# A change to a kernel

A Trainium2 kernel in raw Bass. Each change is traced through the code before it is run; then its result is given, and at the end why.

## The kernel

This version passes the check below. Parts that the changes do not touch are left out, as marked.

~~~python
import concourse.bass as bass
from concourse import mybir
from contextlib import ExitStack
F32 = mybir.dt.float32
I32 = mybir.dt.int32
ALU = mybir.AluOpType
ACT = mybir.ActivationFunctionType
AX = mybir.AxisListType
P = 128
N_TOK = 2048
D = 512
KD = D // P
TILES = N_TOK // P
GROUP = 512
GROUPS = N_TOK // GROUP
# ... lines 16 to 22 left out
DH = D // HEADS
BATCH = 2
T = N_TOK // BATCH
TB = T // P
SCALE = DH ** -0.5
NEG = -1.0e30
# ... lines 29 to 35 left out
    def sem(name):
        taken.append(nc.alloc_semaphore(name))
        return taken[-1]
    return sem
def load_tokens(nc, x_in, x_res, ident):
    x_loaded = [nc.alloc_semaphore(f"x_loaded{q}") for q in range(4)]
    tiles = TILES // len(x_loaded)
    with ExitStack() as ctx:
# ... lines 44 to 51 left out
        def _(pool):
            pool.memset(ident[:, :], 0.0).then_inc(ident_zeroed, 1)
            pool.wait_ge(ident_zeroed, 1)
            pool.affine_select(out=ident[:, :], in_=ident[:, :], compare_op=ALU.not_equal, fill=1.0,
# ... lines 56 to 65 left out
def layernorm_transposed(nc, name, x_res, x_hi, x_lo, ident, weights, x_loaded=None, rows_out=None, addends=None):
# ... lines 67 to 70 left out
    with ExitStack() as ctx:
        sb = lambda n, s: ctx.enter_context(nc.sbuf_tensor(f"{name}_{n}", s, F32))
        XB = 4 if rows_out is not None else 2
        stats, mv, xn = sb("stats", [P, TILES, 6]), sb("mv", [P, TILES, 2]), sb("xn", [P, XB, D])
        second = sb("second", [P, TILES, D]) if addends is not None else None
        var_eps, std, rstd = sb("var_eps", [P, TILES]), sb("std", [P, TILES]), sb("rstd", [P, TILES])
        stage = [sb(f"stage{b}", [P, width]) for b in range(2)]
        ps = [ctx.enter_context(nc.psum_tensor(f"{name}_tps{b}", [P, KD, P], F32)) for b in range(2)]
        sem = semaphores(ctx, nc)
# ... lines 80 to 94 left out
        def _(sp):
            if addends is not None:
                for q in range(Q):
                    for dst, src in zip((x_res, second), addends):
                        sp.dma_start(dst[:, quarter(q), :], src[:N_TOK, :].rearrange("(n p) d -> p n d", p=P)[:, quarter(q), :]).then_inc(parts_loaded[q], 16)
# ... lines 100 to 116 left out
        def _(dve):
            dve.sem_inc(lo_done, 2)
            def tile_stats(i):
                if x_loaded is not None and i % QT == 0:
                    dve.wait_ge(x_loaded[i // QT], 16)
                if addends is not None and i % QT == 0:
                    dve.wait_ge(parts_loaded[i // QT], 32)
                    nc.vector.tensor_tensor(x_res[:, quarter(i // QT), :], x_res[:, quarter(i // QT), :], second[:, quarter(i // QT), :], ALU.add).then_inc(parts_added, 1)
# ... lines 125 to 132 left out
            def low_part(i):
                dve.wait_ge(hi_done, i + 1)
                toks = slice(i * P, (i + 1) * P)
                nc.vector.tensor_tensor(x_lo[:, :, toks], ps[i % 2][:, :, :], x_hi[:, :, toks].bitcast(F32), ALU.subtract).then_inc(lo_done, 1)
# ... lines 137 to 159 left out
        def _(act):
# ... lines 161 to 165 left out
            for i in range(TILES):
                act.wait_ge(transposed, i + 1)
                nc.scalar.copy(x_hi[:, :, i * P:(i + 1) * P], ps[i % 2][:, :, :]).then_inc(hi_done, 1)
# ... lines 169 to 174 left out
        def _(pe):
            with pe.Fori(0, TILES // XB) as turn:
                for b in range(XB):
# ... lines 178 to 180 left out
                    for k in range(KD):
                        last = nc.tensor.transpose(ps[b % 2][:, k, :], xn[:, b, k * P:(k + 1) * P], ident[:, :])
# ... lines 183 to 204 left out
def project_qkv(nc, x_hi, x_lo, w_hi, w_lo, b_qk, b_v, qk, v_rows):
    MT = 2 * D // P
    HT = P // DH
    PS = 4
    BUFS = 3
    STEPS = [(g, m) for g in range(GROUPS) for m in range(MT)]
    V_EVERY = len(STEPS) // TILES
    with ExitStack() as ctx:
        sb = lambda n, s, dt=F32: ctx.enter_context(nc.sbuf_tensor(n, s, dt))
        bias, bias_v = sb("b_qk_sb", [P, MT]), sb("b_v_sb", [P, D])
        hi, lo = sb("qk_hi", [P, BUFS, GROUP], F32R), sb("qk_lo", [P, BUFS, GROUP], F32R)
        ps = [ctx.enter_context(nc.psum_tensor(f"qk_ps{i}", [P, GROUP], F32)) for i in range(PS)]
        ps_v = [ctx.enter_context(nc.psum_tensor(f"v_ps{i}", [P, D], F32)) for i in range(2)]
        sem = nc.alloc_semaphore
# ... lines 219 to 227 left out
        def _(pe):
            for n, (g, m) in enumerate(STEPS):
# ... lines 230 to 233 left out
                for i, (k, a, x) in enumerate(terms):
                    last = nc.tensor.matmul(ps[n % PS][:, :], a[:, k, m * P:(m + 1) * P], x[:, k, toks], start=(i == 0), stop=(i == 3 * KD - 1))
# ... lines 236 to 245 left out
        def _(act):
            act.wait_ge(bias_loaded, 32)
            for n, (_, m) in enumerate(STEPS):
                act.wait_ge(product, n + 1)
                if n >= BUFS:
                    act.wait_ge(hi_stored[n % BUFS], n // BUFS * 16)
                    act.wait_ge(lo_done, n - BUFS + 1)
                nc.scalar.activation(hi[:, n % BUFS, :], ps[n % PS][:, :], ACT.Identity, bias=bias[:, m:m + 1]).then_inc(hi_done, 1)
        @block.vector
        def _(dve):
            for n, (_, m) in enumerate(STEPS):
                dve.wait_ge(hi_done, n + 1)
                if n >= BUFS:
                    dve.wait_ge(lo_stored[n % BUFS], n // BUFS * 16)
                nc.vector.scalar_tensor_tensor(lo[:, n % BUFS, :], ps[n % PS][:, :], bias[:, m:m + 1],
                                               hi[:, n % BUFS, :].bitcast(F32), ALU.add, ALU.subtract).then_inc(lo_done, 1)
                if n % V_EVERY == V_EVERY - 1:
                    t = n // V_EVERY
                    dve.wait_ge(v_product, t + 1)
                    nc.vector.tensor_tensor(v_rows[:, t, :], ps_v[t % 2][:, :], bias_v[:, :], ALU.add).then_inc(v_added, 1)
        @block.sync
        def _(sp):
            sp.dma_start(bias[:, :], b_qk).then_inc(bias_loaded, 16)
            sp.dma_start(bias_v[:, :], b_v.partition_broadcast(P)).then_inc(bias_loaded, 16)
            for n in range(len(STEPS)):
                sp.wait_ge(hi_done, n + 1)
                sp.dma_start(home(n, 0), hi[:, n % BUFS, :].bitcast(F32)).then_inc(hi_stored[n % BUFS], 16)
            for b in range(BUFS):
                sp.wait_ge(hi_stored[b], 16 * len(range(b, len(STEPS), BUFS)))
        @block.gpsimd
        def _(pool):
            for n in range(len(STEPS)):
                pool.wait_ge(lo_done, n + 1)
                pool.dma_start(home(n, 1), lo[:, n % BUFS, :].bitcast(F32)).then_inc(lo_stored[n % BUFS], 16)
            for b in range(BUFS):
                pool.wait_ge(lo_stored[b], 16 * len(range(b, len(STEPS), BUFS)))
def attend(nc, qk, v_rows, yT, all_sums, w_raw, w_split):
    E = 2
    BODIES = HEADS // E
    HALF = T // 2
    HB = TB // 2
    CHUNKS = [(s, max(s * P, t0), t0 + HALF - max(s * P, t0)) for t0 in range(0, T, HALF) for s in range((t0 + HALF) // P)]
    LOWER = [(a, tb, 0, (tb + 1) * P) for a in range(BATCH) for tb in reversed(range(HB))]
    UPPER = [(a, tb, c, min(HALF, (tb + 1) * P - c)) for a in range(BATCH) for tb in reversed(range(HB, TB)) for c in range(0, T, HALF)]
    ROWS = LOWER + UPPER
    NCH = len(CHUNKS)
    N_LOW = len(LOWER)
    PER_UNIT = BATCH * NCH
    RING = 3
    VW = DH + 1
    COL = 64
    K_QK = 3 * DH
    GU, DN = W_GU, W_RAW - W_GU
    CONSTS = 12 + 3 * E
    assert len(ROWS) == PER_UNIT and NCH == 12 and N_LOW == 8 and EXPERTS == 2 * HEADS
    with ExitStack() as ctx:
        sb = lambda n, s, dt=F32: ctx.enter_context(nc.sbuf_tensor(n, s, dt))
        q_st, k_st = [sb(f"q_st{b}", [P, BATCH, T], F32R) for b in range(E)], [sb(f"k_st{b}", [P, BATCH, T], F32R) for b in range(E)]
# ... lines 304 to 313 stand in the diff
        pb = lambda n, w: ctx.enter_context(nc.psum_tensor(n, [P, w], F32))
        ps_r, ps_c = [pb(f"ps_r{b}", HALF) for b in range(2)], [pb(f"ps_c{a}", HALF) for a in range(BATCH)]
# ... lines 316 to 323 stand in the diff
        gu_split, dn_split = sem("e_gu_split"), sem("e_dn_split")
        block = ctx.enter_context(nc.Block())
        unit = lambda it, e: it * E + e
        after = lambda it, e: (it, e + 1) if e + 1 < E else (it + 1, 0)
        before = lambda it, e: (it, e - 1) if e > 0 else (it - 1, E - 1)
        @block.gpsimd
        def _(pool):
            for t, value in ((mask, 0.0), (mask_T, 0.0), (ident, 0.0), (y_st, 1.0)):
                pool.memset(t[:, :], value).then_inc(consts, 1)
            for b in range(E):
# ... lines 334 to 340 stand in the diff
            pool.affine_select(out=ident[:, :], in_=ident[:, :], compare_op=ALU.not_equal, fill=1.0,
                               base=0, pattern=[[-1, P]], channel_multiplier=1).then_inc(consts, 1)
            pool.wait_ge(consts, CONSTS)
            start = lambda it, e: isinstance(it, int) and it == 0 and e == 0
            def load_gu(p, x):
                pool.dma_start(raw_gu[x][:, :], w_raw[bass.ds(p, 1), :, :GU].rearrange("e p c -> p (e c)")).then_inc(gu_loaded[x], 16)
            def load_dn(p, x):
                pool.dma_start(raw_dn[x][:, :], w_raw[bass.ds(p, 1), :, GU:].rearrange("e p c -> p (e c)")).then_inc(dn_loaded[x], 16)
            def take_v(it, e):
                u = unit(it, e)
                if not (isinstance(it, int) and it == 0):
                    pool.wait_ge(pv_done, (u - 1) * PER_UNIT + BATCH * RING)
                    pool.sem_inc(turns_begun, 1)
                nc.gpsimd.tensor_copy(v_pair[e][:, :, :DH], v_rows[:, :, bass.ds(u * DH, DH)]).then_inc(v_ready, 1)
            def split_gate_up(it, e, x, final):
                u = unit(it, e)
                p = u * 2 + x
                hi = gu_parts[x][:, :GU]
                pool.wait_ge(gu_loaded[x], u * 16 + 16)
                pool.sem_inc(turns_begun, 1)
                if not start(it, e):
                    pool.wait_ge(gu_stored[x], u * 16)
                    pool.sem_inc(turns_begun, 1)
                nc.gpsimd.tensor_copy(hi, raw_gu[x][:, :]).then_inc(gu_split, 1)
                pool.wait_ge(gu_split, p * 2 + 1)
                pool.sem_inc(turns_begun, 1)
                nc.gpsimd.tensor_tensor(gu_parts[x][:, GU:], raw_gu[x][:, :], hi.bitcast(F32), ALU.subtract).then_inc(gu_split, 1)
                pool.wait_ge(gu_split, p * 2 + 2)
                pool.sem_inc(turns_begun, 1)
                pool.dma_start(w_split[bass.ds(p, 1), :, :2 * GU].rearrange("e p c -> p (e c)"), gu_parts[x][:, :].bitcast(F32)).then_inc(gu_stored[x], 16)
                if not final:
                    load_gu(p + 2, x)
            def split_down(it, e, x, final):
                u = unit(it, e)
                p = u * 2 + x
                hi, lo, rest = dn_parts[:, :D], dn_parts[:, D:2 * D], dn_parts[:, 2 * D:]
                pool.wait_ge(dn_loaded[x], u * 16 + 16)
                pool.sem_inc(turns_begun, 1)
                if not (start(it, e) and x == 0):
                    pool.wait_ge(dn_stored, p * 16)
                    pool.sem_inc(turns_begun, 1)
                nc.gpsimd.tensor_copy(rest, raw_dn[x][:, D:]).then_inc(dn_split, 1)
                nc.gpsimd.tensor_copy(hi, raw_dn[x][:, :D]).then_inc(dn_split, 1)
                pool.wait_ge(dn_split, p * 4 + 2)
                pool.sem_inc(turns_begun, 1)
                nc.gpsimd.tensor_tensor(lo, raw_dn[x][:, :D], hi.bitcast(F32), ALU.subtract).then_inc(dn_split, 1)
                pool.wait_ge(dn_split, p * 4 + 3)
                pool.sem_inc(turns_begun, 1)
                nc.gpsimd.tensor_tensor(rest[REST_E:, :], raw_dn[x][REST_E:, D:], rest[REST_E:, :].bitcast(F32), ALU.subtract).then_inc(dn_split, 1)
                pool.wait_ge(dn_split, p * 4 + 4)
                pool.sem_inc(turns_begun, 1)
                pool.dma_start(w_split[bass.ds(p, 1), :, 2 * GU:].rearrange("e p c -> p (e c)"), dn_parts[:, :].bitcast(F32)).then_inc(dn_stored, 16)
                if not final:
                    load_dn(p + 2, x)
            def body(it, final):
                for e in range(E):
# ... lines 397 to 401 left out
                load_gu(x, x)
                load_dn(x, x)
            body(0, False)
            with pool.Fori(1, BODIES - 1) as it:
                body(it, False)
            body(BODIES - 1, True)
            for x in range(2):
                pool.wait_ge(gu_stored[x], 16 * HEADS)
            pool.wait_ge(dn_stored, 16 * EXPERTS)
        @block.sync
        def _(sp):
            part = lambda n, u, i, j, half: qk[n][bass.ds(u, 1), i:j, :, :].rearrange("h a d (b t) -> (h a d) b t", b=BATCH)[:, :, half * HALF:(half + 1) * HALF]
            def load_q(it, e, half, loaded):
                for row, i, j in ((0, 0, 2), (2, 0, 1)):
                    sp.dma_start(q_st[e][row * DH:(row + j - i) * DH, :, half * HALF:(half + 1) * HALF].bitcast(F32), part("q", unit(it, e), i, j, half)).then_inc(loaded, 16)
            def load_k(it, e, half, loaded):
                for row, i, j in ((0, 0, 1), (1, 0, 2)):
                    sp.dma_start(k_st[e][row * DH:(row + j - i) * DH, :, half * HALF:(half + 1) * HALF].bitcast(F32), part("k", unit(it, e), i, j, half)).then_inc(loaded, 16)
            def after_column(it, e, j):
                sp.wait_ge(cols_done, unit(it, e) * PER_UNIT + (j + 1) * BATCH)
                sp.sem_inc(loads_begun, 1)
            def store(it, e):
                u = unit(it, e)
                sp.wait_ge(y_done, u * 2 + 4)
                sp.sem_inc(loads_begun, 1)
                for a in range(BATCH):
                    toks = slice(a * T, (a + 1) * T)
                    sp.dma_start(yT[bass.ds(u, 1), :, toks].rearrange("h d t -> (h d) t"), y_st[a * COL:a * COL + DH, :]).then_inc(y_stored, 16)
                    sp.dma_start(all_sums[bass.ds(u, 1), toks], y_st[a * COL + DH:a * COL + DH + 1, :]).then_inc(y_stored, 16)
            def body(it, final):
                for e in range(E):
                    if not final:
                        after_column(it, e, 3)
                        load_q(it + 1, e, 0, low_loaded[e])
                        after_column(it, e, 7)
                        load_k(it + 1, e, 0, low_loaded[e])
                        after_column(it, e, NCH - 1)
                        load_q(it + 1, e, 1, up_loaded[e])
                        load_k(it + 1, e, 1, up_loaded[e])
                    store(it, e)
            sp.sem_inc(y_stored, 64)
            for e in range(E):
                for half, loaded in ((0, low_loaded[e]), (1, up_loaded[e])):
                    load_q(0, e, half, loaded)
                    load_k(0, e, half, loaded)
            with sp.Fori(0, BODIES - 1) as it:
                body(it, False)
            body(BODIES - 1, True)
            sp.wait_ge(y_stored, 64 * (HEADS + 1))
        @block.tensor
        def _(pe):
            pe.sem_inc(pv_done, BATCH * RING)
            def rows(it, e, n):
                a, tb, c, w = ROWS[n]
                ps = ps_r[n % 2]
                if n == 0:
                    pe.wait_ge(low_loaded[e], (it + 1) * 64)
# ... lines 459 to 469 stand in the diff
                if not (isinstance(it, int) and it == 0 and e == 0):
                    pe.wait_ge(shift_ready, u * 4)
                for a in range(BATCH):
                    for t in range(HB):
                        last = nc.tensor.matmul(ps_t[:, a * HALF + t * P:a * HALF + (t + 1) * P], max_cols[:, a, t, :], ident_r[:, :], start=True, stop=True)
                last.then_inc(turned, 1)
            def turn_upper(it, e):
                u = unit(it, e)
                pe.wait_ge(parts_done, u * 4 + 4)
                pe.wait_ge(shift_ready, u * 4 + 2)
                for a in range(BATCH):
                    for t in range(HB):
                        last = nc.tensor.matmul(ps_t[:, a * HALF + t * P:a * HALF + (t + 1) * P], max_cols[:, a, t, :], ident_r[:, :], start=True, stop=True)
                last.then_inc(turned, 1)
            def columns(it, e, j, a):
                u = unit(it, e)
                s, t0, width = CHUNKS[j]
                if j in (0, 4) and a == 0:
                    pe.wait_ge(shift_ready, u * 4 + 2 + j // 2)
                pe.wait_ge(exp_done, u * PER_UNIT + j * BATCH + a + 1)
                diagonal = t0 == s * P
                last = nc.tensor.matmul(ps_c[a][:, :width], k_st[e][:, a, s * P:(s + 1) * P], q_st[e][:, a, t0:t0 + width], start=True, stop=not diagonal)
                if diagonal:
                    last = nc.tensor.matmul(ps_c[a][:, :P], ident_bf[:, :], mask_T[:, :], start=False, stop=True)
                last.then_inc(cols_done, 1)
            def output(it, e, j, a):
                u = unit(it, e)
                s, t0, width = CHUNKS[j]
                if j == 0 and a == 0:
                    pe.wait_ge(v_ready, u + 1)
                if j in (0, 4) and a == 0:
                    pe.wait_ge(y_done, u * 2 + 1 + j // 4)
                pe.wait_ge(exp_done, u * PER_UNIT + j * BATCH + a + 1 + BATCH)
                nc.tensor.matmul(ps_y[a * COL:a * COL + VW, t0:t0 + width], v_pair[e][:, a * TB + s, :], probs[a][j % RING][:, :width],
                                 start=(s == 0), stop=(t0 + width == (s + 1) * P)).then_inc(pv_done, 1)
            def outputs(it, e, first):
                for j in (first, first + 1):
                    for a in range(BATCH):
                        output(it, e, j, a)
            def body(it, first, final):
                for e in range(E):
                    more = not (final and e == E - 1)
                    for j in range(NCH):
                        for a in range(BATCH):
                            columns(it, e, j, a)
                            if more:
                                rows(*after(it, e), j * BATCH + a)
                        if j == 0 and not (first and e == 0):
                            outputs(*before(it, e), NCH - 2)
                        if j >= 2 and j % 2 == 0:
                            outputs(it, e, j - 2)
                        if j == 1:
                            turn_upper(it, e)
                        if more and j == 7:
                            turn_lower(*after(it, e))
            pe.wait_ge(consts, CONSTS)
            for n in range(PER_UNIT):
                rows(0, 0, n)
                if n == PER_UNIT // 2:
                    turn_lower(0, 0)
            body(0, True, False)
            with pe.Fori(1, BODIES - 1) as it:
                body(it, False, False)
            body(BODIES - 1, False, True)
            outputs(BODIES - 1, E - 1, NCH - 2)
        @block.scalar
        def _(act):
            act.sem_inc(exp_done, BATCH)
            act.wait_ge(consts, CONSTS)
            def shift(it, e, half):
                u = unit(it, e)
                act.wait_ge(turned, u * 2 + half + 1)
                for a in range(BATCH):
                    nc.scalar.copy(q_st[e][K_QK:, a, half * HALF:(half + 1) * HALF], ps_t[K_QK:, a * HALF:(a + 1) * HALF]).then_inc(shift_ready, 1)
            def body(it, final):
                act.wait_ge(warmed, it + 1)
                nc.scalar.activation(warm[:, :], ident[:, 0:1], ACT.Exp).then_inc(warmed, 1)
                for e in range(E):
                    for j, (_, _, width) in enumerate(CHUNKS):
                        for a in range(BATCH):
                            n = unit(it, e) * PER_UNIT + j * BATCH + a
                            act.wait_ge(pv_done, n + 1)
                            act.wait_ge(cols_done, n + 1)
                            nc.scalar.activation(probs[a][j % RING][:, :width], ps_c[a][:, :width], ACT.Exp, scale=SCALE).then_inc(exp_done, 1)
                        if j == 2:
                            shift(it, e, 1)
                        if j == 8 and not (final and e == E - 1):
                            shift(*after(it, e), 0)
            act.sem_inc(warmed, 1)
            shift(0, 0, 0)
            with act.Fori(0, BODIES - 1) as it:
                body(it, False)
            body(BODIES - 1, True)
        @block.vector
        def _(dve):
            dve.wait_ge(consts, 8 + E)
            nc.vector.tensor_copy(ident_bf[:, :], ident[:, :]).then_inc(consts, 1)
            nc.vector.tensor_copy(ident_r[:, :], ident[:, :]).then_inc(consts, 1)
            nc.vector.tensor_copy(max_cols[:, :, :, :].rearrange("p a b t -> p (a b t)"), raw_gu[0][:, :T]).then_inc(consts, 1)
            nc.vector.memset(ps_y[:, :], 0.0).then_inc(consts, 1)
            for b in range(E):
                for a in range(BATCH):
                    nc.vector.tensor_copy(k_st[b][K_QK:, a, :], y_st[K_QK:, :]).then_inc(consts, 1)
            dve.wait_ge(consts, CONSTS)
            dve.sem_inc(max_done, 2)
# ... lines 575 to 590 stand in the diff
                dve.wait_ge(parts_done, u * 4 + half * 2 + 1)
                nc.vector.tensor_tensor(max_cols[:, :, :, K_QK + 1], blocks, max_cols[:, :, :, K_QK].bitcast(F32), ALU.subtract).then_inc(parts_done, 1)
            def evacuate(it, e, half):
                u = unit(it, e)
                toks = slice(half * HALF, (half + 1) * HALF)
                dve.wait_ge(pv_done, u * PER_UNIT + (PER_UNIT if half else 8) + BATCH * RING)
                if half == 0:
                    dve.wait_ge(y_stored, (u + 1) * 64)
                nc.vector.tensor_copy(y_st[:, toks], ps_y[:, toks]).then_inc(y_done, 1)
            def maxima(it, e, n0, n1):
                for n in range(n0, n1):
                    maximum(it, e, n)
            def body(it, first, final):
                for e in range(E):
                    more = not (final and e == E - 1)
                    if more:
                        maxima(*after(it, e), 0, 6)
                    if not (first and e == 0):
                        evacuate(*before(it, e), 1)
                    if more:
                        maxima(*after(it, e), 6, N_LOW)
                        parts(*after(it, e), 0)
                        maxima(*after(it, e), N_LOW, 12)
                    evacuate(it, e, 0)
                    if more:
                        maxima(*after(it, e), 12, PER_UNIT)
                        parts(*after(it, e), 1)
            maxima(0, 0, 0, N_LOW)
            parts(0, 0, 0)
            maxima(0, 0, N_LOW, PER_UNIT)
            parts(0, 0, 1)
            body(0, True, False)
            with dve.Fori(1, BODIES - 1) as it:
                body(it, False, False)
            body(BODIES - 1, False, True)
            evacuate(BODIES - 1, E - 1, 1)
def output_projection(nc, x_res, yT, all_sums, inv_sums, wo_hi, wo_lo, bo):
    SUB = GROUP // P
    with ExitStack() as ctx:
        sb = lambda n, s, dt=F32: ctx.enter_context(nc.sbuf_tensor(n, s, dt))
        y = [sb(f"o_y{b}", [P, KD, GROUP]) for b in range(2)]
        y_hi, y_lo = [sb(f"y_hi{b}", [P, KD, GROUP], F32R) for b in range(2)], [sb(f"y_lo{b}", [P, KD, GROUP], F32R) for b in range(2)]
        inv = [sb(f"o_inv{b}", [P, KD, GROUP]) for b in range(2)]
        bo_all, sums = sb("bo_all", [P, D]), sb("o_sums", [P, HEADS * N_TOK // P])
        HT = P // DH
        ps_o = [ctx.enter_context(nc.psum_tensor(f"o_ps_o{b}", [P, D], F32)) for b in range(SUB)]
        sem = nc.alloc_semaphore
        loaded = [sem(f"o_loaded{b}") for b in range(2)]
        sums_loaded, inverted, inv_stored, y_ready = sem("sums_loaded"), sem("sums_inverted"), sem("inv_stored"), sem("o_y_ready")
        bo_loaded, bo_added, hi_done, lo_done, product, added = (
            sem("bo_loaded"), sem("bo_added"), sem("o_hi_done"), sem("o_lo_done"), sem("o_product"), sem("o_added"))
        block = ctx.enter_context(nc.Block())
        @block.sync
        def _(sp):
            rows = sums.shape[1]
            toks = lambda g: slice(g * GROUP, (g + 1) * GROUP)
            def load_y(g):
# ... lines 648 to 666 left out
        def _(pool):
            pool.wait_ge(bo_loaded, 16)
            with pool.Fori(0, TILES) as i:
                nc.gpsimd.tensor_tensor(x_res[:, bass.ds(i, 1), :], x_res[:, bass.ds(i, 1), :], bo_all[:, :], ALU.add).then_inc(bo_added, 1)
# ... lines 671 to 690 left out
        def _(dve):
            def add(g):
                for s in range(SUB):
# ... lines 694 to 696 left out
                    nc.vector.tensor_tensor(x_res[:, i, :], ps_o[s][:, :], x_res[:, i, :], ALU.add).then_inc(added, 1)
            dve.wait_ge(sums_loaded, 16)
            nc.vector.reciprocal(sums[:, :], sums[:, :]).then_inc(inverted, 1)
            for g in range(GROUPS):
# ... lines 701 to 704 left out
                if g > 0:
                    add(g - 1)
            add(GROUPS - 1)
EXPERTS = 32
# ... lines 709 to 722 left out
PER_EXPERT = N_TOK // SLOTS
# ... lines 724 to 737 left out
        sb = lambda n, s, dt=F32: ctx.enter_context(nc.sbuf_tensor(n, s, dt))
# ... lines 739 to 753 left out
def route(nc, x_res, x_hi, x_lo, gw_hi, gw_lo, routing, chosen, ident, zeros, acc, x_rows, acc_ready, pads_ready):
    TAKEN = -3.0e38
    with ExitStack() as ctx:
        sb = lambda n, s: ctx.enter_context(nc.sbuf_tensor(n, s, F32))
# ... lines 758 to 762 left out
        ps = ctx.enter_context(nc.psum_tensor("ps_logits", [P, TILES, EXPERTS], F32))
        sem = nc.alloc_semaphore
        product, copied, turned, exp_done, step = sem("logits_done"), sem("logits_copied"), sem("logits_turned"), sem("r_exp_done"), sem("route_step")
# ... lines 766 to 779 left out
        def _(pe):
# ... lines 781 to 785 left out
            for i in range(TILES):
                if i % (TILES // GROUPS) == 0:
                    pe.wait_ge(copied, i // (TILES // GROUPS) + 1)
                last = nc.tensor.transpose(ps[:, i, :], logits_T[:, i * P:(i + 1) * P], ident[:EXPERTS, :EXPERTS])
            last.then_inc(turned, 1)
        @block.scalar
        def _(act):
# ... lines 793 to 795 left out
            act.wait_ge(turned, 1)
            nc.scalar.copy(logits[:, :, :], ps[:, :, :]).then_inc(copied, 1)
            act.wait_ge(step, TILES + 1)
            nc.scalar.activation(weight[:, :, :], shifted[:, :, :], ACT.Exp).then_inc(exp_done, 1)
        @block.vector
        def _(dve):
# ... lines 802 to 811 left out
            dve.wait_ge(exp_done, 1)
            nc.vector.tensor_tensor(routing[:, :, :], weight[:, :, :], chosen[:, :, :], ALU.mult).then_inc(step, 1)
            dve.wait_ge(step, 2 * TILES + 3)
            nc.vector.reduce_sum(total[:, :], routing[:, :, :], AX.X).then_inc(step, 1)
# ... lines 816 to 819 left out
def dispatch(nc, routing, chosen, x_rows, meta, block_meta, token_of, pads_ready):
    E, C, RT, B = EXPERTS, BLOCK_COLS, 8, 3
    with ExitStack() as ctx:
        sb = lambda n, s, dt=F32: ctx.enter_context(nc.sbuf_tensor("d_" + n, s, dt))
        chosen_bf, before, ones = sb("chosen_bf", [P, TILES, E], BF16), sb("before", [P, P], BF16), sb("ones", [P, P], BF16)
        token_i, block_i, fill_i, turn_i = sb("token_i", [P, TILES], I32), sb("block_i", [P, C], I32), sb("fill_i", [P, PER_EXPERT], I32), sb("turn_i", [P, RT], I32)
        token, block_no, fill, turn_at, one = sb("token", [P, TILES]), sb("block_no", [P, C]), sb("fill", [P, PER_EXPERT]), sb("turn_at", [P, RT]), sb("one", [P, E])
# ... lines 827 to 836 left out
        expert, order, order_prev, new, turns = [sb(n, [P, C]) for n in ("expert", "order", "order_prev", "new", "turns")]
# ... lines 838 to 841 left out
        sem = lambda n: new_sem("d_" + n)
# ... lines 843 to 852 left out
        def _(pool):
# ... lines 854 to 856 left out
            pool.affine_select(out=before[:, :], in_=before[:, :], compare_op=ALU.is_gt, fill=0.0,
# ... lines 858 to 865 left out
        def _(act):
            act.wait_ge(places_ready, 1)
            for n, i in enumerate(FAR_TILES):
# ... lines 869 to 874 left out
                nc.scalar.activation(at_place[i % B][:, :, :], apart[n % 2][:, :, :], ACT.Relu, scale=-1.0, bias=1.0).then_inc(far_place_done, 1)
# ... lines 876 to 909 left out
        def _(dve):
# ... lines 911 to 913 left out
            for dst, src in ((fill, fill_i), (places, places_i), (token, token_i), (block_no, block_i), (turn_at, turn_i), (pad_row, pad_i)):
                nc.vector.tensor_copy(dst[:, :], src[:, :]).then_inc(converted, 1)
# ... lines 916 to 919 left out
            nc.vector.tensor_tensor(filled[:, :, :], count[:, :].unsqueeze(2).to_broadcast([P, E, PER_EXPERT]), fill[:, :].unsqueeze(1).to_broadcast([P, E, PER_EXPERT]), ALU.is_gt).then_inc(planned, 1)
            dve.wait_ge(planned, 2)
            nc.vector.reduce_sum(n_blocks[:, :], filled[:, :, :], AX.X).then_inc(planned, 1)
            dve.wait_ge(planned, 3)
            nc.vector.tensor_tensor_scan(upto[:, :], one[:, :], n_blocks[:, :], 0.0, ALU.mult, ALU.add).then_inc(planned, 1)
# ... lines 925 to 928 left out
            nc.vector.tensor_scalar(base[:, :], start_block[:, :], float(SLOTS), 1.0, ALU.mult, ALU.add).then_inc(planned, 1)
            dve.wait_ge(planned, 7)
            dve.wait_ge(ranked, 1)
            nc.vector.tensor_tensor(slot[:, :, :], ps_rank[:, :, :], base[:, :].unsqueeze(1).to_broadcast([P, TILES, E]), ALU.add).then_inc(placed, 1)
# ... lines 933 to 951 left out
            nc.vector.reduce_sum(expert[:, :], past[:, :, :], AX.X).then_inc(planned, 1)
# ... lines 953 to 955 left out
            nc.vector.reduce_sum(order[:, :], past_used[:, :, :E - 1], AX.X).then_inc(planned, 1)
            nc.vector.reduce_sum(order_prev[:, :], prev_used[:, :, :E - 1], AX.X).then_inc(planned, 1)
            dve.wait_ge(planned, 14)
            nc.vector.tensor_tensor(new[:, :], order[:, :], order_prev[:, :], ALU.not_equal).then_inc(planned, 1)
            nc.vector.tensor_tensor(turned_past[:, :, :], order[:, :].unsqueeze(2).to_broadcast([P, C, RT]), turn_at[:, :].unsqueeze(1).to_broadcast([P, C, RT]), ALU.is_ge).then_inc(planned, 1)
            dve.wait_ge(planned, 16)
            nc.vector.reduce_sum(turns[:, :], turned_past[:, :, :], AX.X).then_inc(planned, 1)
            nc.vector.tensor_scalar_min(meta_i[:, 0, :], expert[:, :], float(E - 1)).then_inc(planned, 1)
            nc.vector.scalar_tensor_tensor(meta_i[:, 2, :], block_no[:, :], 0.0, new[:, :], ALU.is_equal, ALU.add).then_inc(planned, 1)
            dve.wait_ge(planned, 19)
            nc.vector.scalar_tensor_tensor(meta_i[:, 1, :], turns[:, :], -float(RING), order[:, :], ALU.mult, ALU.add).then_inc(planned, 1)
# ... lines 967 to 982 left out
            nc.vector.scalar_tensor_tensor(token_of[:, :], ps_token[:, :], -1.0, empty[:, :], ALU.add, ALU.add)
def experts(nc, x_res, ident, x_rows, acc, block_meta, token_of, w_split, acc_ready, lut, idx, w_ffn):
# ... lines 985 to 993 left out
    STEPS = 19
    assert BLOCKS % U == 0 and BODIES == EARLY_LOOKUPS and LUT == 16
    with ExitStack() as ctx:
        sb = lambda n, s, dt=F32: ctx.enter_context(nc.sbuf_tensor("m_" + n, s, dt))
# ... lines 998 to 1007 left out
        pb = lambda n, s: [ctx.enter_context(nc.psum_tensor(f"m_ps_{n}{b}", s, F32)) for b in range(2)]
        ps_x, ps_u, ps_h, ps_y = pb("x", [P, KD, P]), pb("u", [P, 512]), pb("h", [P, 2, 2 * P]), pb("y", [P, D])
        sem = lambda n: nc.alloc_semaphore("m_" + n)
        w_loaded = [sem(f"w_loaded{b}") for b in range(U)]
        x_loaded, scattered = [sem(f"x_loaded{b}") for b in range(X_TURNS)], [sem(f"scattered{b}") for b in range(TURNS)]
        x_turned, x_hi_done, x_lo_done, up_done, silu_done, h_done, h_turned, h_hi_done, h_lo_done, down_done, y_done = [
            sem(n) for n in ("x_turned", "x_hi_done", "x_lo_done", "up_done", "silu_done", "h_done", "h_turned", "h_hi_done", "h_lo_done", "down_done",
                             "y_done")]
        lut_loaded, lut_ready, idx_loaded, lookup_step, levels_begun, loads_begun, w_stored = [
# ... lines 1017 to 1022 left out
        def _(sp):
            def load(it, b):
# ... lines 1025 to 1032 left out
                for dst, first, width in ((gate_up, 0, W_UP), (down, 2 * W_GU, D)):
                    src = rows[:, first:first + dst.shape[1] * width].rearrange("p (r c) -> p r c", c=width)
                    sp.dma_start(dst.bitcast(F32), src, cond=new, bounds_check="skip_entire_dma").then_inc(w_loaded[b], 16)
# ... lines 1036 to 1039 left out
        def _(pool):
# ... lines 1041 to 1047 left out
            def scatter(j):
                pool.wait_ge(y_done, j + 1)
                if j >= 2:
                    pool.wait_ge(scattered[(j - 2) % TURNS], (j - 2) // TURNS * 16 + 16)
                pool.indirect_dma_start(acc[j % 2], rows_at(j), y[j % TURNS], None,
                                        bounds_check=PADDED - 1, oob_is_err=True, compute_op=ALU.add).then_inc(scattered[j % TURNS], 16)
# ... lines 1054 to 1062 left out
        def _(pe):
# ... lines 1064 to 1090 left out
            def down(m, b):
                place = ring_place(m)
                pe.wait_ge(h_lo_done, m + 1)
                if later(m - 1):
                    pe.wait_ge(y_done, m - 1)
# ... lines 1096 to 1120 left out
        def _(act):
# ... lines 1122 to 1136 left out
            def take_y(m, b, turn):
# ... lines 1138 to 1140 left out
                nc.scalar.copy(y[b], ps_y[b % 2][:, :]).then_inc(y_done, 1)
            def step(it, b):
# ... lines 1143 to 1151 left out
                if exists(own[0]) and b == 7 and not (isinstance(it, int) and it == BODIES - 1):
                    act.wait_ge(lookup_step, it * STEPS + 4)
                    act.sem_inc(loads_begun, 1)
                    load_idx(it + 1)
                if exists(own[0]) and b == 14:
                    act.wait_ge(lookup_step, it * STEPS + STEPS)
                    act.sem_inc(loads_begun, 1)
# ... lines 1159 to 1258 left out
CHUNKS = N_TOK // CHUNK_TOK
SEQ_TOK = N_TOK // 2 // S_HEADS
STEPS = SEQ_TOK // CHUNK_TOK
SEQS = 4
# ... lines 1263 to 1268 left out
def state_space(nc, x_res, ident, expert_sums, w_proj, w_dt, w_out, lut, idx, w_ffn):
# ... lines 1270 to 1272 left out
    with ExitStack() as ctx:
        sb = lambda n, s: ctx.enter_context(nc.sbuf_tensor(n, s, F32))
        csT, decay, a_chunk, mask = sb("csT", [P, CHUNKS]), sb("decay", [P, CHUNKS]), sb("a_chunk", [P, CHUNKS // 2]), sb("scan_mask", [P, P])
        early = sb("early", [P, TILES * D])
        second = early[:, :].rearrange("p (n d) -> p n d", n=TILES)
# ... lines 1278 to 1284 left out
        project(nc, x_res, expert_sums, second, w_dt, w_proj, proj, ident, z_dram, cs_dram, csT, decay, a_chunk, mask, lut, idx, w_ffn, first_loads)
        scan(nc, x_res, ident, proj, cs_dram, csT, decay, a_chunk, mask, w_out, bx, cs_all, c_st, bx_loaded, c_loaded, gate_loaded, cs_loaded)
# ... lines 1287 to 1296 left out
def project(nc, x_res, expert_sums, second, w_dt, w_proj, proj, ident, z_dram, cs_dram, csT, decay, a_chunk, mask, lut, idx, w_ffn, first_loads):
# ... lines 1298 to 1306 left out
    with ExitStack() as ctx:
        sb = lambda n, s, dt=F32: ctx.enter_context(nc.sbuf_tensor(n, s, dt))
# ... lines 1309 to 1321 left out
        ps = [ctx.enter_context(nc.psum_tensor(f"s_ps{g}", [P, GROUP], F32)) for g in range(GROUPS)]
# ... lines 1323 to 1326 left out
        sem = semaphores(ctx, nc)
# ... lines 1328 to 1337 left out
        z_loaded, step, act_step, turned, cs_stored, numbered = [
# ... lines 1339 to 1344 left out
        def _(sp):
            def load_parts(p):
                for dst, src in zip((x_res, second), expert_sums):
                    sp.dma_start(dst[:, pair(p), :], src[:N_TOK, :].rearrange("(n p) d -> p n d", p=P)[:, pair(p), :]).then_inc(parts_loaded[p], 16)
# ... lines 1349 to 1436 left out
        def _(pe):
# ... lines 1438 to 1456 left out
            def tile_group(m, b, g):
                pe.wait_ge(out_done, m * GROUPS + g + 1)
                terms = [(w_hi[b], x_hi), (w_lo[b], x_hi), (w_hi[b], x_lo)]
                for n, (k, (w, x)) in enumerate([(k, t) for k in range(KD) for t in terms]):
                    last = nc.tensor.matmul(ps[g][:, :], w[:, k, :], x[:, k, of_group(g)], start=(n == 0), stop=(n == 3 * KD - 1))
# ... lines 1462 to 1483 left out
            nc.tensor.transpose(ps_n, order[:, :], ident[:, :]).then_inc(turned, 1)
# ... lines 1485 to 1491 left out
        def _(act):
# ... lines 1493 to 1500 left out
            def take_out(m, b, g, func):
                act.wait_ge(product, m * GROUPS + g + 1 + 2 * GROUPS)
                nc.scalar.activation(out[b][:, of_group(g)], ps[g][:, :], func).then_inc(out_done, 1)
# ... lines 1504 to 1536 left out
        def _(dve):
            nc.vector.memset(ones[:, :, :], 1.0).then_inc(step, 1)
            def pair_moments(p):
                dve.wait_ge(parts_loaded[p], 32)
                nc.vector.tensor_tensor(x_res[:, pair(p), :], x_res[:, pair(p), :], second[:, pair(p), :], ALU.add).then_inc(parts_added, 1)
# ... lines 1542 to 1581 left out
            for a in range(H):
                nc.vector.tensor_tensor_scan(cs[:, a, :], ones[:, a, :], la[:, a, :], 0.0, ALU.mult, ALU.add).then_inc(step, 1)
# ... lines 1584 to 1588 left out
            dve.wait_ge(turned, 1)
# ... lines 1590 to 1597 left out
            nc.vector.tensor_scalar(mask[:, :], order[:, :], order_col[:, :], NEG, ALU.is_lt, ALU.mult).then_inc(step, 1)
# ... lines 1599 to 1634 left out
def scan(nc, x_res, ident, proj, cs_dram, csT, decay, a_chunk, mask, w_out, bx0, cs0, c0, bx_loaded, c_loaded, gate_loaded, cs_loaded):
# ... lines 1636 to 1638 left out
    NC = SEQS * STEPS
# ... lines 1640 to 1642 left out
    with ExitStack() as ctx:
        sb = lambda n, s: ctx.enter_context(nc.sbuf_tensor(n, s, F32))
# ... lines 1645 to 1657 left out
        pb = lambda n, w=512: ctx.enter_context(nc.psum_tensor(n, [P, w], F32))
        ps_sc, ps_y = pb("s_ps_sc", HALVES * 512), pb("s_ps_y", PER_HALF * 512)
        ps_bx, ps_st, ps_o = pb("s_ps_bx"), pb("s_ps_st"), [pb(f"s_ps_o{b}") for b in range(2)]
        sem = nc.alloc_semaphore
        w_loaded, loads_begun, turns_begun, bx_ready = sem("s_w_loaded"), sem("s_loads_begun"), sem("s_turns_begun"), sem("bx_ready")
        bx_done, sc_done, expo_done, exp_done, cdec_exp, cdec_done = [
            sem(n) for n in ("bx_done", "sc_done", "expo_done", "s_exp_done", "cdec_exp", "cdec_done")]
        x_out, b_out, att_done, st_done, dec_done, state_done, y_done, gated_done, o_done, o_added = [
# ... lines 1666 to 1676 left out
        def _(sp):
# ... lines 1678 to 1693 left out
            with sp.Fori(0, BODIES - 1) as it:
                for b in range(2):
                    g = it * 2 + b
                    sp.wait_ge(bx_ready, (g + 1) * STEPS)
                    sp.sem_inc(loads_begun, 1)
                    all_bx(g + 2, b)
                    sp.wait_ge(expo_done, (g + 1) * STEPS)
                    sp.sem_inc(loads_begun, 1)
                    sp.wait_ge(cdec_exp, (g + 1) * LINKS)
                    sp.sem_inc(loads_begun, 1)
                    load_cs(sp, cs_dram, cs_all[b], g + 2, cs_loaded[b])
                    sp.wait_ge(cdec_done, (g + 1) * LINKS)
                    sp.sem_inc(loads_begun, 1)
                    all_c(g + 2, b)
                    sp.wait_ge(gated_done, (g + 1) * STEPS + 1)
                    sp.sem_inc(loads_begun, 1)
                    load_gate(it + 1, b)
        @block.gpsimd
        def _(pool):
            pool.sem_inc(sc_done, 2)
            with pool.Fori(0, BODIES) as it:
                for b in range(2):
                    for k in range(STEPS):
                        if k == 0:
                            pool.wait_ge(bx_loaded[b], it * 64 + 64)
                            pool.sem_inc(turns_begun, 1)
                        pool.wait_ge(sc_done, (it * 2 + b) * STEPS + k + 1)
                        pool.sem_inc(turns_begun, 1)
# ... lines 1722 to 1724 left out
        def _(pe):
            pe.sem_inc(y_done, 2)
# ... lines 1727 to 1756 left out
            def outputs(it, b, k):
# ... lines 1758 to 1765 left out
                dst = lambda half, pair: ps_y[rows_of(half), pair * 512:pair * 512 + P]
                for pair in range(PER_HALF):
                    for half in range(HALVES):
                        s = half * PER_HALF + pair
                        last = nc.tensor.matmul(dst(half, pair), x_nat[k % 2][:, s, :], att[k % 2][:, s, :], start=True, stop=(k == 0))
                if k > 0:
                    for pair in range(PER_HALF):
                        for half in range(HALVES):
                            last = nc.tensor.matmul(dst(half, pair), state[k % 2][rows_of(half), pair, :], c_dec[k % 2][rows_of(half), pair, :], start=False, stop=True)
                last.then_inc(y_done, 1)
# ... lines 1776 to 1807 left out
        def _(act):
            act.sem_inc(x_out, 1)
            act.sem_inc(b_out, 1)
            def bring_out(it, b, k):
# ... lines 1812 to 1814 left out
                act.wait_ge(y_done, n + 1)
                turned = ps_bx[:, :].rearrange("p (s c) -> p s c", s=SEQS)
                for half in range(HALVES):
                    seqs = slice(half * PER_HALF, (half + 1) * PER_HALF)
                    last = nc.scalar.copy(x_nat[k % 2][:, seqs, :], turned[:, seqs, rows_of(1 - half)])
                last.then_inc(x_out, 1)
                for s in range(SEQS):
                    last = nc.scalar.activation(b_dec[k % 2][:, s, :], turned[:, s, rows_of(s // PER_HALF)], ACT.Copy,
                                                scale=decay[:, bass.ds(g * NC + s * STEPS + k, 1)])
# ... lines 1824 to 1832 left out
            with act.Fori(0, BODIES) as it:
                for b in range(2):
                    for k in range(STEPS):
# ... lines 1836 to 1839 left out
                        nc.scalar.activation(att[k % 2][:, :, :], att[k % 2][:, :, :], ACT.Exp).then_inc(exp_done, 1)
        @block.vector
        def _(dve):
# ... lines 1843 to 1846 left out
            def add_out(it, b, tt):
# ... lines 1848 to 1850 left out
                nc.vector.tensor_tensor(row, ps_o[tt][:, :], row, ALU.add).then_inc(o_added, 1)
            def weigh(it, b, k):
# ... lines 1853 to 1856 left out
                dve.wait_ge(y_done, n + 1)
                for s in range(SEQS):
                    c = s * STEPS + k
                    last = nc.vector.scalar_tensor_tensor(att[k % 2][:, s, :], cs_all[b][:, c * P:(c + 1) * P], csT[:, bass.ds(g * NC + c, 1)],
                                                          mask[:, :], ALU.subtract, ALU.add)
# ... lines 1862 to 1870 left out
            def apply_decay(it, b, k):
                n = (it * 2 + b) * STEPS + k
                dve.wait_ge(sc_done, n + 3)
                dve.wait_ge(exp_done, n + 1)
# ... lines 1875 to 1882 left out
            def update_state(it, b, k):
# ... lines 1884 to 1886 left out
                dve.wait_ge(y_done, n + 2)
                dve.wait_ge(st_done, g * LINKS + k + 1)
                if k > 0:
                    dve.wait_ge(dec_done, g * (LINKS - 1) + k)
                    nc.vector.tensor_tensor(state[(k + 1) % 2][:, :, :], new, state_dec[:, :, :], ALU.add).then_inc(state_done, 1)
                else:
                    nc.vector.tensor_copy(state[1][:, :, :], new).then_inc(state_done, 1)
            def gate_outputs(it, b, k):
# ... lines 1895 to 1899 left out
                dve.wait_ge(y_done, n + 3)
# ... lines 1901 to 1932 left out
def lut_feed_forward(nc, x_res, ident, w_ffn):
# ... lines 1934 to 1943 left out
    with ExitStack() as ctx:
        sb = lambda n, s, dt=F32: ctx.enter_context(nc.sbuf_tensor(n, s, dt))
# ... lines 1946 to 1956 left out
        sem = nc.alloc_semaphore
# ... lines 1958 to 1964 left out
        def _(sp):
            def load(j, b, rows):
                sp.wait_ge(w_lo_done, j + 1)
                for part, w in ((0, gate), (1, up)):
                    dst = raw[b][:, part, :].rearrange("p (k i) -> p k i", i=P)[:, :, :rows]
                    sp.dma_start(dst, w[:, :, bass.ds(j * P, rows)]).then_inc(loaded[b], 16)
# ... lines 1971 to 1977 left out
        def _(pe):
            pe.sem_inc(down_done, 2)
            def up_product(it, r):
# ... lines 1981 to 1984 left out
                for ps, part in ((ps_g, 0), (ps_u, 1)):
                    terms = [(w_hi[b], x_hi), (w_lo[b], x_hi), (w_hi[b], x_lo)]
                    for m, (k, (w, x)) in enumerate([(k, t) for k in range(KD) for t in terms]):
                        last = nc.tensor.matmul(ps[r2][:rows, :], w[:, part, k * P:k * P + rows], x[:, k, g * GROUP:(g + 1) * GROUP],
# ... lines 1989 to 2041 left out
        def _(dve):
# ... lines 2043 to 2050 left out
            def add_run(it, r):
                n = it * RUNS + r
                dve.wait_ge(down_done, n + 3)
                for s in range(SUB):
                    i = (r % GROUPS) * SUB + s
                    nc.vector.tensor_tensor(x_res[:, i, :], ps_o[s][:, :], x_res[:, i, :], ALU.add).then_inc(added, 1)
# ... lines 2057 to 2130 left out
~~~

## The check

Each version is built for the chip and then run in the instruction-level simulator with its race detector on. The run must end, and the outputs must be finite and agree with the reference within bounds. A version can fail by a data race, a semaphore race, a deadlock, NaN or inf, wrong values, a read of memory that it has not written, or a refusal by the build. The simulator fills memory that was never written with NaN and refuses most reads of bytes that still belong to an earlier tile. The race detector takes semaphore waits and drains, with what follows from them, as order. Queue order serves between TensorE's matmuls and transposes, except in the row-tile case below; on another engine it does not order a compute instruction's write after an earlier compute instruction's read, whatever the distance. It also counts as data races, when nothing orders them, two engines on one PSUM bank and 32-partition quadrant, reads included; two matmuls from different row tiles of one tiling mode into one bank and quadrant; and two Pool instructions in which different Q7 cores both read or both write the same 16 partitions, the cores being counted from each operand's start partition. A wait on an engine's compute instruction covers its earlier compute instructions. Most reads of SBUF or PSUM bytes last written under another tensor's name are refused, padding included.

## Change 1, to the kernel above

~~~diff
--- before.py
+++ after.py
@@ -304,10 +304,10 @@
         v_pair = [sb(f"v_pair{b}", [P, TILES, VW]) for b in range(E)]
         probs = [[sb(f"probs{a}{b}", [P, HALF]) for b in range(RING)] for a in range(BATCH)]
         y_st = sb("y_st", [P, T])
-        neg_max, second = sb("neg_max", [P, BATCH, TB]), sb("second_max", [P, BATCH, HB])
+        neg_max = sb("neg_max", [P, BATCH, TB])
         max_cols = sb("max_cols", [P, BATCH, HB, P], F32R)
         ident, ident_r = sb("att_ident", [P, P]), sb("ident_r", [P, P], F32R)
-        ident_bf, mask, mask_T = sb("ident_bf", [P, P], BF16), sb("causal_mask", [P, P], BF16), sb("causal_mask_T", [P, P], BF16)
+        ident_bf, mask, mask_T = sb("ident_bf", [P, P], BF16), sb("causal_mask", [P, HALF]), sb("causal_mask_T", [P, P], BF16)
         warm = sb("exp_warm", [P, 1])
         raw_gu, raw_dn = [sb(f"e_raw_gu{x}", [P, GU]) for x in range(2)], [sb(f"e_raw_dn{x}", [P, DN]) for x in range(2)]
         gu_parts, dn_parts = [sb(f"e_gu_parts{x}", [P, 2 * GU], F32R) for x in range(2)], sb("e_dn_parts", [P, 3 * D], F32R)
@@ -316,8 +316,8 @@
         ps_t, ps_y = pb("ps_turned", T), pb("ps_y", T)
         sem = semaphores(ctx, nc)
         low_loaded, up_loaded = [sem(f"qk_low_loaded{b}") for b in range(E)], [sem(f"qk_up_loaded{b}") for b in range(E)]
-        consts, rows_done, max_done, joined, parts_done, turned, shift_ready, cols_done, exp_done, v_ready, pv_done, y_done, y_stored, turns_begun, loads_begun, warmed = [
-            sem(n) for n in ("att_consts", "rows_done", "max_done", "max_joined", "max_parts_done", "max_turned", "shift_ready", "cols_done", "exp_done", "v_ready",
+        consts, rows_done, max_done, maxima_begun, parts_done, turned, shift_ready, cols_done, exp_done, v_ready, pv_done, y_done, y_stored, turns_begun, loads_begun, warmed = [
+            sem(n) for n in ("att_consts", "rows_done", "max_done", "maxima_begun", "max_parts_done", "max_turned", "shift_ready", "cols_done", "exp_done", "v_ready",
                              "pv_done", "y_done", "y_stored", "v_turns_begun", "q_loads_begun", "exp_warmed")]
         gu_loaded, dn_loaded = [sem(f"e_gu_loaded{x}") for x in range(2)], [sem(f"e_dn_loaded{x}") for x in range(2)]
         gu_stored, dn_stored = [sem(f"e_gu_stored{x}") for x in range(2)], sem("e_dn_stored")
@@ -334,7 +334,7 @@
                 pool.memset(v_pair[b][:, :, DH:], 1.0).then_inc(consts, 1)
             pool.memset(raw_gu[0][:, :T], 0.0).then_inc(consts, 1)
             pool.wait_ge(consts, 5 + E)
-            pool.affine_select(out=mask[:, :], in_=mask[:, :], compare_op=ALU.is_ge, fill=NEG,
+            pool.affine_select(out=mask[:, HALF - P:], in_=mask[:, HALF - P:], compare_op=ALU.is_ge, fill=NEG,
                                base=0, pattern=[[-1, P]], channel_multiplier=1).then_inc(consts, 1)
             pool.affine_select(out=mask_T[:, :], in_=mask_T[:, :], compare_op=ALU.is_ge, fill=NEG,
                                base=0, pattern=[[1, P]], channel_multiplier=-1).then_inc(consts, 1)
@@ -459,11 +459,7 @@
                 if n == N_LOW:
                     pe.wait_ge(up_loaded[e], (it + 1) * 64)
                 pe.wait_ge(max_done, unit(it, e) * PER_UNIT + n + 1)
-                diagonal = c + w == (tb + 1) * P
-                last = nc.tensor.matmul(ps[:, :w], q_st[e][:K_QK, a, tb * P:(tb + 1) * P], k_st[e][:K_QK, a, c:c + w], start=True, stop=not diagonal)
-                if diagonal:
-                    last = nc.tensor.matmul(ps[:, w - P:w], ident_bf[:, :], mask[:, :], start=False, stop=True)
-                last.then_inc(rows_done, 1)
+                nc.tensor.matmul(ps[:, :w], q_st[e][:K_QK, a, tb * P:(tb + 1) * P], k_st[e][:K_QK, a, c:c + w], start=True, stop=True).then_inc(rows_done, 1)
             def turn_lower(it, e):
                 u = unit(it, e)
                 pe.wait_ge(parts_done, u * 4 + 2)
@@ -575,16 +571,20 @@
             dve.sem_inc(y_done, 2)
             def maximum(it, e, n):
                 a, tb, c, w = ROWS[n]
-                dst = neg_max[:, a, tb:tb + 1] if c == 0 else second[:, a, tb - HB:tb - HB + 1]
+                dst = neg_max[:, a, tb:tb + 1]
                 dve.wait_ge(rows_done, unit(it, e) * PER_UNIT + n + 1)
-                nc.vector.tensor_reduce(dst, ps_r[n % 2][:, :w], AX.X, ALU.max, negate=True).then_inc(max_done, 1)
+                if c + w != (tb + 1) * P:
+                    nc.vector.tensor_reduce(dst, ps_r[n % 2][:, :w], AX.X, ALU.max, negate=True).then_inc(max_done, 1)
+                    return
+                if c > 0:
+                    dve.wait_ge(max_done, unit(it, e) * PER_UNIT + n + 2)
+                dve.sem_inc(maxima_begun, 1)
+                nc.vector.tensor_tensor_reduce(ps_r[n % 2][:, :w], ps_r[n % 2][:, :w], mask[:, HALF - w:], scale=-1.0, scalar=dst if c > 0 else -NEG,
+                                               op0=ALU.add, op1=ALU.min, accum_out=dst).then_inc(max_done, 1)
             def parts(it, e, half):
                 u = unit(it, e)
                 blocks = neg_max[:, :, half * HB:(half + 1) * HB]
                 dve.wait_ge(max_done, u * PER_UNIT + (PER_UNIT if half else N_LOW) + 2)
-                if half:
-                    nc.vector.tensor_tensor(blocks, blocks, second[:, :, :], ALU.min).then_inc(joined, 1)
-                    dve.wait_ge(joined, u + 1)
                 if not (isinstance(it, int) and it == 0 and e == 0 and half == 0):
                     dve.wait_ge(turned, u * 2 + half)
                 nc.vector.tensor_copy(max_cols[:, :, :, K_QK], blocks).then_inc(parts_done, 1)
~~~

### Trace

1. The hunks, in order.
 - Hunk 1 drops `second` and makes `mask` fp32 `[P, HALF]`, where it was bf16 `[P, P]`.
 - Hunk 2 swaps semaphore `joined` for `maxima_begun`.
 - Hunk 3 runs the mask's `affine_select` on columns `HALF - P:` only.
 - Hunk 4 removes the mask matmul from `rows`; one matmul now increments `rows_done`.
 - Hunk 5 makes `maximum` fuse mask, negation and min through `tensor_tensor_reduce` on diagonal chunks. It writes `ps_r` in place, accumulates into `neg_max`, and drops the join in `parts`.

2. Constants. D is 512. `EXPERTS == 2 * HEADS` with 32 experts gives HEADS 16, so DH is 32 and K_QK is 96. T is 1024, TB 8, HALF 512, HB 4 and PER_UNIT 24. `LOWER` holds 8 rows, all with c = 0 and w = (tb+1)·128, so w is 512, 384, 256, 128. `UPPER` holds 16 rows, with tb 7 to 4 and c 0 then 512. At c = 0, w is 512; at c = 512, w is 512, 384, 256, 128.

3. Space. `mask` grows from 256 to 2048 bytes per partition and `second` gives back 32, so growth is 1760 bytes. The widths `GU`, `DN` and the tensors live outside are not all printed, so the total cannot be formed. The growth is small.

4. Mask contents. The Pool loop memsets `mask[:, :]` with 0.0 over all 512 columns. After `pool.wait_ge(consts, 5 + E)`, that is 4 + 2 + 1 = 7 increments, the select covers columns 384 to 511, exactly 128, matching `pattern=[[-1, P]]`. Row p and local column f keep 0 when p - f ≥ 0 and get -1e30 otherwise. `rows` uses `q_st` as stationary, so output partitions are queries and columns are keys; keeping f ≤ p is causal.
 The slice `mask[:, HALF - w:]` has width w, and its last 128 columns are the triangle. For w = 128 it is columns 384 on; for w = 512 it is everything. A diagonal chunk always ends with its diagonal block, so the alignment holds for all four widths.

5. Who orders the mask's writes before the DVE read? `consts` gets 7 + 3 selects from Pool, then 4 + 4 from DVE: 18, equal to `CONSTS = 12 + 3 * E`. `dve.wait_ge(consts, CONSTS)` stands before the first `maximum`, so it closes both the memset and the select. The removed matmul's other operand, `ident_bf`, is still read in `columns`, beside `mask_T`, which stays bf16.

6. PE side. `diagonal` was the only use of the mask there. One matmul per row now has `start=True, stop=True`, still one `rows_done` increment per n. The bank holds 512 fp32, one matmul's limit. `start=True` clears the written bits, and per the Trainium skill's PSUM page VectorE writes neither set nor clear them, so DVE's in-place data cannot be added into the next row product.

7. Does PE overwrite a bank while DVE is writing it? PE waits `max_done >= u*24 + n + 1`; with the initial `dve.sem_inc(max_done, 2)` that means maxima through n - 2 are complete, the last user of `ps_r[n % 2]`. For n = 2 the value 3 requires maximum 0. The increment is on the fused instruction itself, covering its output and accumulator. DVE waits `rows_done >= u*24 + n + 1` first. Both directions are held by waits.

8. Operand legality. The fused instruction has one PSUM tensor input, `ps_r`, and one SBUF input, `mask`; the VectorE limit is one from PSUM. The PSUM output is fp32, a 4-byte dtype, as VectorE writes require. Only one SBUF tensor input exists, so the two-quadrant hang condition has no A. The `[P, 1]` scalar is fp32 in SBUF from partition 0. In-place input and output match element by element. The Trainium skill does not say which arguments `tensor_tensor_reduce` accepts or where `scale` sits; the reading taken is (in0 + in1)·scale, reduced by min from `scalar`.

9. Values under that reading. The output is -(score + mask): masked entries about +1e30, the rest -score. The min from `-NEG` = 1e30 is the negated maximum over allowed keys. Every diagonal row has at least its own key. For UPPER at c = 0, `tensor_reduce(... negate=True)` gives -max of the first 512 keys. The next row starts from it and takes the min with the second chunk, which is what the removed `ALU.min` join made.

10. Is `dst` read before the previous write lands? UPPER visits c = 0 then c = 512 of one (a, tb) consecutively. For unit 0, n = 9, `dve.wait_ge(max_done, 0 + 9 + 2)` asks 11: the initial 2 plus nine maxima, 0 to 8. Maximum 8 is the producer. At n = 23 it asks 25, maxima 0 to 22. For unit 5, n = 9, it asks 131 = 2 + 120 + 9. The same wait orders the second write to `dst` after the first. Only earlier DVE instructions supply it, so it cannot deadlock.

11. Does the next unit overwrite `neg_max` while `parts` reads it? DVE queue order does not order a write after a read here. Lower half: rows of unit u + 1 are issued after `turn_lower(u)`, which waits `parts_done` u·4 + 2, so the DVE wait on `rows_done` carries that back. Upper half: `turn_upper(u)` waits u·4 + 4 at j = 1, after rows 0 to 3 of the next unit. These write only the lower half; upper rows begin at n = 8, when j = 4. Both the copy and the subtraction are covered.

12. `parts` after the join's removal. Its removed wait on `joined` protected the joined result; now the final writer of `blocks` is a maximum, and the wait for `max_done` u·24 + 24 + 2 covers all 24. For half 0, 8 + 2 covers the lower eight. The `parts_done` increments are unchanged, so PE's thresholds still match.

13. `maxima_begun` has no waiter, so its increments cannot race with a wait. It separates waits from the fused instruction. No printed line still uses `joined` or `second` in `attend`.

14. Weighing. No fault is found. The riskiest access is the fused reduce's read of `dst` as its starting value, closed by `dve.wait_ge(max_done, unit(it, e) * PER_UNIT + n + 2)`. The remaining doubt is the instruction's argument semantics and acceptance by the build. A pass is expected.

Verdict before the run: it passes the check (chance of passing: 83 in 100).

### Result

The version passed the check. It also gave the right result on a Trainium2 chip.

## Why change 1 passed

A near version failed with a data race:

~~~text
RaceCondition: Single-core race (core 0)
WRITE(masked_scores) without proper synchronization with prior op WRITE(masked_scores) which is DVE instruction #129, but this WRITE is only synchronized with DVE instructions through #128.
Prior Instruction I-3970 : DVE TENSOR_TENSOR_REDUCE_ADD_MIN out=[dt.float32@masked_scores_set:[[512, 128], [1, 512]], dt.float32@neg_max_set+3:[[16, 128], [1, 1]]] in=[dt.float32@ps_r0_set:[[512, 128], [1, 512]], dt.float32@causal_mask_set:[[512, 128], [1, 512]], 1000000000000000000000000000000, -1] isa_opcode=174 verify=True op_name=TENSOR_TENSOR_REDUCE_ADD_MIN rd1_en=True subdim=0 shape=CustomDveShape.TTSS imm2=0.0 row=1 perf_max=0 stateful=False 
[cut]
~~~

From that version to this one (the hunks that bear on the fault; one other is left out):

~~~diff
--- before.py
+++ after.py
@@ -309,5 +309,4 @@
         ident, ident_r = sb("att_ident", [P, P]), sb("ident_r", [P, P], F32R)
         ident_bf, mask, mask_T = sb("ident_bf", [P, P], BF16), sb("causal_mask", [P, HALF]), sb("causal_mask_T", [P, P], BF16)
-        masked = sb("masked_scores", [P, HALF])
         warm = sb("exp_warm", [P, 1])
         raw_gu, raw_dn = [sb(f"e_raw_gu{x}", [P, GU]) for x in range(2)], [sb(f"e_raw_dn{x}", [P, DN]) for x in range(2)]
@@ -581,6 +579,6 @@
                 if c > 0:
                     dve.wait_ge(max_done, unit(it, e) * PER_UNIT + n + 2)
-                dve.sem_inc(turns, 1)
-                nc.vector.tensor_tensor_reduce(masked[:, :w], ps_r[n % 2][:, :w], mask[:, HALF - w:], scale=-1.0, scalar=dst if c > 0 else -NEG,
+                dve.sem_inc(maxima_begun, 1)
+                nc.vector.tensor_tensor_reduce(ps_r[n % 2][:, :w], ps_r[n % 2][:, :w], mask[:, HALF - w:], scale=-1.0, scalar=dst if c > 0 else -NEG,
                                                op0=ALU.add, op1=ALU.min, accum_out=dst).then_inc(max_done, 1)
             def parts(it, e, half):
~~~

The weak place is the full-width output that `tensor_tensor_reduce` writes besides `accum_out`. In the near version every diagonal row wrote it to one buffer, `masked[:, :w]`. The message's prior instruction writes `neg_max_set+3` and 512 columns from `ps_r0` with starting value 1e30: row n = 0 (a 0, tb 3). The later write is cut off; likely it is row n = 1, 384 columns wide.

Before row 1, DVE waits only for `rows_done` u·24 + 2. PE issued that row after `max_done` ≥ u·24 + 2, which, with `dve.sem_inc(max_done, 2)`, does not include row 0's maximum. This matches "#129 ... only synchronized with DVE instructions through #128". DVE queue order did not count for write after write: the message decides this.

Here the output is `ps_r[n % 2][:, :w]`. Row 1 writes the other bank. Row 2 returns to `ps_r0`, but DVE waits for `rows_done` u·24 + 3, and PE first passed `pe.wait_ge(max_done, unit(it, e) * PER_UNIT + n + 1)` with n = 2, which needs maximum 0. So PE's round trip orders each reuse. For c > 0, `dve.wait_ge(max_done, unit(it, e) * PER_UNIT + n + 2)` also waits for the preceding maximum, whose result is read as `dst`.

The trace in hindsight. The forecast was right. Step 7 decided it: PE waits for maximum n - 2 and DVE waits for row n, which also orders the in-place outputs two rows apart, though the step asked only about PE against DVE. Step 14 named the read of `dst` as riskiest; the near run broke on the full output instead. Step 3 rested on widths left out, so its total was not formed; steps 8 and 9 rested on a reading of the instruction's arguments. The pass settles that the build accepts it, that it fits, and that the values agree, in the simulator and on the chip run.

To carry over. When a reduction becomes a fused instruction that also writes its full elementwise output, find what orders each reuse of that output buffer on the same engine, not only the accumulator.
